# A change to a kernel

A Trainium2 kernel in Tile. Each change is traced through the code before it is run; then its result is given, and at the end why.

## The inputs

From the reference program:

~~~python
kernel_name = 'mk_xattn_ffn_d1_seqx_r2_9b4629'
~~~

The reference program's inputs, by name, type and shape:

~~~text
x: float32 [8, 1024, 512]
ctx_768: float32 [8, 64, 384]
L0_xattn_Wq: float32 [512, 512]
L0_xattn_Wk: float32 [384, 512]
L0_xattn_Wv: float32 [384, 512]
L0_xattn_Wo: float32 [512, 512]
L0_xattn_bo: float32 [512]
L0_ffn_w_gate: float32 [2048, 512]
L0_ffn_w_up: float32 [2048, 512]
L0_ffn_w_down: float32 [512, 2048]
~~~

## The kernel

This version passes the check below. Parts that the changes do not touch are left out, as marked.

~~~python
from contextlib import ExitStack
import concourse.bass as bass
import concourse.tile as tile
from concourse import mybir
from concourse.bass import ts
from concourse.masks import make_identity
from concourse._compat import with_exitstack
F32 = mybir.dt.float32
BF16 = mybir.dt.bfloat16
U16 = mybir.dt.uint16
FP8 = mybir.dt.float8e4
AF = mybir.ActivationFunctionType
ALU = mybir.AluOpType
AX = mybir.AxisListType
PSUM = bass.MemoryType.PSUM
ET = mybir.EngineType
ALL = {ET.PE, ET.Activation, ET.DVE, ET.Pool, ET.SP}
P = 128
HEADS = 8
EPS = 1e-5
CLIP = 1e-5
MAGIC = 12582912.0
# ... lines 23 to 37 left out
):
    nc = tc.nc
    B, S, D = x.shape
    L, C = context.shape[1:]
    FF = w_gate.shape[0]
    ND = D // P
    NC = C // P
    NF = FF // P
    NS = FF // 512
    BL = B * L
    NT = S // P
    NQ = NT // 2
    NU = B * NT
    LEAD = 6
    HALF = FF // 2
    assert D == 512 and L * 2 == P and D == HEADS * 64 and BL == 512
    const = ctx.enter_context(tc.tile_pool(name="const", bufs=1))
    apool = ctx.enter_context(tc.tile_pool(name="apool", bufs=1))
    small = ctx.enter_context(tc.tile_pool(name="small", bufs=4))
    fpool = ctx.enter_context(tc.tile_pool(name="fpool", bufs=2))
    psum = ctx.enter_context(tc.tile_pool(name="psum", bufs=1, space=PSUM))
    ctx.enter_context(tc.manual_schedule(engines=ALL))
    rounds = {"product": [6, 7], "bank": [0, 1, 2, 3, 4, 5], "x": [6], "z": [7], "y": [7]}
    def next_bank(kind, name):
        n = rounds[kind].pop(0)
        rounds[kind].append(n)
        return psum.tile([P, 512], F32, tag=f"bank_{n}", name=name)
    def product(name):
        return next_bank("product", name)
    def bank(name):
        return next_bank("bank", name)
    def transposed(name):
        return bank(name).rearrange("p (n m) -> p n m", n=ND)
    ident = const.tile([P, P], F32, name="ident")
    make_identity(nc, ident)
    magic = const.tile([P, 1], F32, name="magic")
    nc.vector.memset(magic, MAGIC)
    minus_magic = const.tile([P, 1], F32, name="minus_magic")
    nc.vector.memset(minus_magic, -MAGIC)
    neg_half = const.tile([P, 3], F32, name="neg_half")
    nc.gpsimd.memset(neg_half, -0.5)
    wq_t = const.tile([P, ND, D], F32, name="wq_t")
    wo_sb = const.tile([P, ND, D], F32, name="wo_sb")
    bo_sb = const.tile([P, D], F32, name="bo_sb")
    k_t = const.tile([P, ND, BL], F32, name="k_t")
    v_t = const.tile([P, ND, BL], F32, name="v_t")
    wg_t = const.tile([P, NF, ND // 2, P], U16, name="wg_t")
    arena = const.tile([P, 2 * ND * FF], BF16, name="arena")
# ... lines 86 to 92 left out
    )
    def every_other(pairs, e):
        return pairs.bitcast(FP8).rearrange("p (m e) -> p e m", e=2)[:, e]
    def in_chunks(whole):
        return whole.rearrange("q (c p e) -> q c e p", p=P, e=2)
    def as_chunks(row):
        return row.rearrange("q (c e p) -> q c e p", p=P, e=2)
    score_rooms = [const.tile([P, ND, 512], F32, name=f"score_w_{i}") for i in range(3)]
    value_rooms = [const.tile([P, ND, D], F32, name=f"value_w_{i}") for i in range(3)]
    x_room = const.tile([P, 12 * D], F32, name="x_room")
    ones = x_room[:, 10 * D :][:, :P]
    nc.vector.memset(ones, 1.0)
    ln_room = const.tile([P, 4 * D], F32, name="ln_room")
    room = const.tile([P, 6 * D * 2], F32, name="room")
    h_rooms = [room[:, ts(i, 2 * D)] for i in range(3)]
    hq_rooms = [room[:, 6 * D + i * D :][:, :D].bitcast(BF16) for i in range(2)]
# ... lines 109 to 112 left out
    LATE = NU - 10
# ... lines 114 to 116 left out
    w_step = const.tile([P, 3], F32, name="w_step")
    w_scale = const.tile([P, 3], F32, name="w_scale")
    x_in = x.rearrange("b (p q r) d -> b q p r d", p=P, q=NQ)
    x_out = out.rearrange("b (p q r) d -> b q p r d", p=P, q=NQ)
    x_tiles = {}
    def load_x(pair):
        t = x_room[:, ts(pair % 6, 2 * D)].rearrange("p (r d) -> p r d", r=2)
        nc.sync.dma_start(out=t, in_=x_in[pair // NQ, pair % NQ])
        x_tiles[pair] = t
    def x_tile(i):
        return x_tiles[i // 2][:, i % 2, :]
    at = 0
    def early(*shape):
        nonlocal at
        n = 2 * shape[0] * shape[1]
        t = arena[:, at : at + n].bitcast(F32).rearrange("p (n d) -> p n d", n=shape[0])
        at += n
        return t
# ... lines 135 to 139 left out
    def transpose_context(c):
        held["context", c] = pt = transposed(f"ctx_tp_{c}")
        for k in range(NC):
            n, d = (0, k) if c == NC else (1 + k, c)
            nc.tensor.transpose(pt[:, k, :], ctx_sb[:, n, ts(d, P)], ident)
    def copy_context(c, copy):
        frm = held["context", c][:, :NC, :]
        if c == NC:
            copy(ctx_t[:, :, : 2 * L], frm)
        else:
            copy(ctx_t[:, c, 2 * L :], frm.rearrange("p n m -> p (n m)"))
    early_cols, late_cols = slice(0, 2 * L), slice(2 * L, BL)
    def project_context(w_sb, j, cols, name):
        pm = bank(f"{name}_{j}")[:, : cols.stop - cols.start]
        for c in range(NC):
            nc.tensor.matmul(
                pm, lhsT=w_sb[:, c, ts(j, P)], rhs=ctx_t[:, c, cols],
                start=(c == 0), stop=(c == NC - 1),
            )
        held[name, j] = pm
    def copy_projected(to, j, cols, name, copy):
        copy(to[:, j, cols], held[name, j])
    def transpose_wq(j):
        held["wq", j] = pt = transposed(f"wq_tp_{j}")
        for n in range(ND):
            nc.tensor.transpose(pt[:, n, :], wq_sb[:, n, ts(j, P)], ident)
    def centre_wq(j):
        row = held["wq", j].rearrange("p n m -> p (n m)")
        st = small.tile([P, 6], F32, tag="st", name=f"st_wq_{j}")
        nc.vector.bn_stats(st, row)
        mv = small.tile([P, 2], F32, tag="mv", name=f"mv_wq_{j}", bufs=8)
        nc.vector.bn_aggr(mv, st)
        nc.vector.tensor_scalar(wq_t[:, j, :], row, mv[:, 0:1], 0.125, ALU.subtract, ALU.mult)
    score_w, value_w = {}, {}
    held = {}
    def score_products(two, c):
        for b in (2 * two, 2 * two + 1):
            score_w[b] = score_rooms[b % 3]
        pm = [bank(f"score_ps_{two}_{c}_{h}") for h in range(2)]
# ... lines 179 to 185 left out
        held["score", c] = pm
    def score_copies(two, c, h, copy):
        frm = held["score", c][h].rearrange("p (j b l) -> p b j l", j=ND, b=2)
        for b in range(2):
            to = score_w[2 * two + b][:, c, :].rearrange("p (j h l) -> p h j l", j=ND, h=2)
            copy(to[:, h], frm[:, b])
    def value_products(two, j):
        for b in (2 * two, 2 * two + 1):
            value_w[b] = value_rooms[b % 3]
        pm = [bank(f"value_ps_{two}_{j}_{h}") for h in range(2)]
        for h in range(2):
            rows = slice(64 * h, 64 * h + 64)
            nc.tensor.matmul(
                pm[h], lhsT=v_t[rows, j, ts(two, 2 * L)], rhs=wo_sb[rows, j, :],
                start=True, stop=True,
            )
        held["value", j] = pm
    def value_copies(two, j, h, copy):
        for b in range(2):
            to = value_w[2 * two + b][64 * h : 64 * h + 64, j, :]
            frm = held["value", j][h][64 * b : 64 * b + 64, :]
            if j == 0 and h == 0:
                nc.vector.tensor_tensor(to, frm, bo_sb[64 * b : 64 * b + 64, :], ALU.add)
            else:
                copy(to, frm)
    def mean_var(src, name, to=None):
        st = small.tile([P, 6], F32, tag="st", name=f"st_{name}")
        nc.vector.bn_stats(st, src)
        if to is None:
            to = small.tile([P, 2], F32, tag="mv", name=f"mv_{name}", bufs=8)
        nc.vector.bn_aggr(to, st)
        return to
    def inverse_std(var, name):
        n = var.shape[1]
        ve = small.tile([P, n], F32, tag=f"ve_{n}", name=f"ve_{name}")
        nc.gpsimd.tensor_scalar(ve, var, EPS, 1.0, ALU.add, ALU.mult)
        rs = small.tile([P, n], F32, tag=f"rs_{n}", name=f"rs_{name}", bufs=8)
        nc.gpsimd.tensor_tensor(rs, ve, neg_half[:, :n], ALU.pow)
        return rs
    def norm_stats(*tiles):
        tiles = [t for t in tiles if t]
        n = len(tiles)
        mv = small.tile([P, n, 2], F32, tag=f"mv_{n}", name=f"mv_{tiles[0].name}", bufs=8)
        for i, t in enumerate(tiles):
            t.x = x_tile(t.i)
            t.mv = mean_var(t.x, t.name, mv[:, i, :])
        rs = inverse_std(mv[:, :, 1], tiles[0].name)
        for i, t in enumerate(tiles):
            t.rs = rs[:, i : i + 1]
    def act_scale(am, steps, name, dq=None):
        step = small.tile([P, 1], F32, tag="step", name=f"step_{name}")
        nc.vector.tensor_scalar(step, am, CLIP, 1.0 / 127.0, ALU.max, ALU.mult)
        scale = small.tile([P, 1], F32, tag="scale", name=f"scale_{name}")
        nc.vector.reciprocal(scale, step)
        if dq is None:
            dq = small.tile([P, 2], F32, tag="dq", name=f"dq_{name}")
        n = steps.shape[1]
        nc.vector.tensor_scalar(dq[:, :n], steps, step, None, ALU.mult)
        return scale, dq
    def split(src, name, room):
        halves = apool.tile([P, 2, D], U16, tag=f"{room}2", name=f"split_{name}")
        nc.gpsimd.tensor_copy(halves, src.bitcast(U16).rearrange("p (d h) -> p h d", h=2))
        halves_t = apool.tile([P, 2 * ND, P], U16, tag=f"{room}2_t", name=f"split_t_{name}")
        nc.sync.dma_start_transpose(out=halves_t, in_=halves.rearrange("p h d -> p (h d)"))
        return halves_t
    def join(copy, halves_t, name):
        whole = apool.tile(
            [P, ND, P], F32, tag=f"{name[0]}_t", name=f"{name[0]}_t_{name}", bufs=2
        )
        copy(
            whole.rearrange("p c t -> p (c t)").bitcast(U16).rearrange("p (m h) -> p h m", h=2),
            halves_t.rearrange("p (h c) t -> p h (c t)", h=2),
        )
        return whole
    class Attention:
        def __init__(self, i):
            self.i, self.b, self.name = i, i // NT, f"a{i}"
        def transpose_x(self):
            self.x = x_tile(self.i)
            self.pt = transposed(f"x_tp_{self.name}")
            for c in range(ND):
                nc.tensor.transpose(self.pt[:, c, :], self.x[:, ts(c, P)], ident)
        def copy_x(self):
            self.x_t = apool.tile([P, ND, P], F32, tag="x_t", name=f"x_t_{self.name}", bufs=2)
            nc.scalar.copy(self.x_t, self.pt)
        def split_x(self):
            self.x = x_tile(self.i)
            self.x2_t = split(self.x, f"x_{self.name}", "x")
        def join_x(self):
            self.x_t = join(nc.scalar.copy, self.x2_t, f"x_{self.name}")
        def split_p(self, room="p"):
            self.p2_t = split(self.p.rearrange("p h l -> p (h l)"), f"p_{self.name}", room)
        def join_p(self, copy):
            self.p_t = join(copy, self.p2_t, f"p_{self.name}")
        def scores(self, chunks):
            if chunks[0] == 0:
                self.pm = product(f"scores_{self.name}")
            for c in chunks:
                nc.tensor.matmul(
                    self.pm, lhsT=self.x_t[:, c, :], rhs=score_w[self.b][:, c, :],
                    start=(c == 0), stop=(c == ND - 1),
                )
        def new_p(self):
            self.p = apool.tile([P, HEADS, L], F32, tag="p", name=f"p_{self.name}", bufs=2)
        def less_maximum(self, scores=None):
            if scores is None:
                scores = self.pm.rearrange("p (h l) -> p h l", h=HEADS)
                self.new_p()
            pm = scores
            mx = small.tile([P, HEADS], F32, tag="mx", name=f"mx_{self.name}")
            nc.vector.tensor_reduce(mx, pm, AX.X, ALU.max)
            nc.vector.tensor_tensor(
                self.p, pm, mx.unsqueeze(2).to_broadcast([P, HEADS, L]), ALU.subtract
            )
        def exponentials(self):
            nc.scalar.activation(self.p, self.p, AF.Exp, scale=self.rs)
        def sums(self):
            sm = small.tile([P, HEADS], F32, tag="sm", name=f"sm_{self.name}")
            nc.vector.tensor_reduce(sm, self.p, AX.X, ALU.add)
            self.rc = small.tile([P, HEADS], F32, tag="rc", name=f"rc_{self.name}")
            nc.vector.reciprocal(self.rc, sm)
        def probabilities(self):
            rc = self.rc.unsqueeze(2).to_broadcast([P, HEADS, L])
            nc.gpsimd.tensor_tensor(self.p, self.p, rc, ALU.mult)
        def transpose_p(self):
            self.pt = transposed(f"p_tp_{self.name}")
            p = self.p.rearrange("p h l -> p (h l)")
            for j in range(ND):
                nc.tensor.transpose(self.pt[:, j, :], p[:, ts(j, P)], ident)
        def copy_p(self):
            self.p_t = apool.tile([P, ND, P], F32, tag="p_t", name=f"p_t_{self.name}", bufs=2)
            nc.scalar.copy(self.p_t, self.pt)
        def output(self, chunks):
            if chunks[0] == 0:
                self.pm = product(f"attn_{self.name}")
            for j in chunks:
                nc.tensor.matmul(
                    self.pm, lhsT=self.p_t[:, j, :], rhs=value_w[self.b][:, j, :],
                    start=(j == 0), stop=(j == ND - 1),
                )
        def residual(self):
            nc.vector.tensor_tensor(self.x, self.pm, self.x, ALU.add)
    def block(w, i, j):
        return w[:, ts(i, 2), ts(j, 2 * P)]
    def weight_sums(w, sums, which=(1, 3, 2, 4)):
        w11, w12, w21, w22 = (block(w, i, j) for i in range(2) for j in range(2))
        for n in which:
            to, plus, less = {
                1: (sums[0], w12, w11), 2: (sums[1], w22, sums[0]),
                3: (w12, w22, w12), 4: (sums[2], w21, sums[1]),
            }[n]
            nc.gpsimd.tensor_tensor(to, plus, less, ALU.subtract)
    class Seven:
        def __init__(self, name, lefts, w, sums):
            self.name, self.lefts, self.w, self.sums, self.banks = name, lefts, w, sums, {}
        def left(self, t, i):
            return self.lefts[t][:, ts(i, 2), :]
        def add(self):
            p11, p12, p21, p22 = (self.left(t, i) for t in range(2) for i in range(2))
            s1, s2, s3, s4 = block_sums
            nc.gpsimd.tensor_tensor(s1, p21, p22, ALU.add)
            nc.gpsimd.tensor_tensor(s2, s1, p11, ALU.subtract)
            nc.gpsimd.tensor_tensor(s3, p11, p21, ALU.subtract)
            nc.gpsimd.tensor_tensor(s4, p12, s2, ALU.subtract)
        def product(self, which):
            s1, s2, s3, s4 = block_sums
            p, w, first = {
                "x1": (self.left(0, 0), block(self.w, 0, 0), True),
                "x2": (s2, self.sums[1], False),
                "x3": (s3, block(self.w, 0, 1), False),
                "x4": (self.left(1, 1), self.sums[2], False),
                "z1": (s1, self.sums[0], True),
                "z2": (s4, block(self.w, 1, 1), False),
                "y": (self.left(0, 1), block(self.w, 1, 0), True),
            }[which]
            if first:
                self.banks[which[0]] = next_bank(which[0], f"{which[0]}_{self.name}")
            pm = self.banks[which[0]][:, : 2 * P]
            for c in range(2):
                nc.tensor.matmul(
                    pm, lhsT=p[:, c, :], rhs=w[:, c, :], start=first and c == 0,
                    stop=c == 1, skip_group_check=not first,
                )
            return pm
    class Pair:
        def __init__(self, i):
            self.tiles = att[2 * i], att[2 * i + 1]
            self.b, self.name = self.tiles[0].b, f"pair{i}"
        def start_scores(self):
            lefts = [t.x_t for t in self.tiles]
            self.seven = Seven(f"s_{self.name}", lefts, score_w[self.b], score_sums)
        def start_output(self):
            lefts = [t.p_t for t in self.tiles]
            self.seven = Seven(f"o_{self.name}", lefts, value_w[self.b], value_sums)
# ... lines 380 to 382 left out
        }
        def scores(self, which):
            pm = self.seven.product(which)
            if which == "y":
                for t in self.tiles:
                    t.new_p()
            t, n = self.places[which]
            to = self.tiles[t].p.rearrange("p h l -> p (h l)")[:, ts(n, 2 * P)]
            if which in ("y", "x2", "z1", "x4"):
                return lambda: nc.scalar.copy(to, pm)
            return lambda: nc.vector.tensor_tensor(to, to, pm, ALU.add)
        def output(self, which):
            pm = self.seven.product(which)
            t, n = self.places[which]
            to = self.tiles[t].x[:, ts(n, 2 * P)]
            return lambda: nc.vector.tensor_tensor(to, to, pm, ALU.add)
    class FeedForward:
        def __init__(self, i):
            self.i, self.name = i, f"f{i}"
            self.last = i == NU - 1
        def normalise(self):
            self.ln = ln_room[:, ts(self.i % 2, D)]
            nc.vector.tensor_scalar(
                self.ln, self.x, self.mv[:, 0:1], self.rs, ALU.subtract, ALU.mult
            )
        def scale_x(self):
            am = small.tile([P, 1], F32, tag="am", name=f"am_x_{self.name}")
            nc.vector.tensor_reduce(am, self.ln, AX.X, ALU.max, apply_absolute_value=True)
            late = late_dq[:, ts(self.i % 8, 2)] if self.i >= LATE else None
            self.scale, self.dq = act_scale(am, w_step[:, 0:2], f"x_{self.name}", late)
        def quantise_x(self):
            self.round_x()
            self.shrink_x()
            self.turn_x()
        def round_x(self):
            nc.scalar.activation(self.ln, self.ln, AF.Identity, bias=magic, scale=self.scale)
        def shrink_x(self):
            self.xq = fpool.tile([P, D], BF16, tag="xq", name=f"xq_{self.name}", bufs=1)
            nc.gpsimd.tensor_scalar(
                as_chunks(self.xq), in_chunks(self.ln), -MAGIC, 1.0, ALU.add, ALU.mult
            )
        def turn_x(self):
            if self.i >= LATE:
                self.xq_t = late_xq_t[:, ts(self.i % 8, ND), :]
            else:
                self.xq_t = fpool.tile([P, ND, P], BF16, tag="xq_t", name=f"xq_t_{self.name}")
            nc.sync.dma_start_transpose(out=self.xq_t, in_=self.xq)
        def gate_up(self, s):
            if s == 0:
                self.h, self.ps = [], {}
                n = 4 if self.last else 2
                self.am = small.tile([P, n], F32, tag="am_h", name=f"am_h_{self.name}")
            if s % 2 == 0:
                self.h.append(h_rooms[(2 * self.i + s // 2) % 3])
            pg = bank(f"g_{self.name}_{s}")
            pu = bank(f"u_{self.name}_{s}")
            for ps, w_t in ((pg, wg_t), (pu, wu_t)):
                for c in range(ND):
                    rhs = w_t[:, ts(s, 4), c // 2, :].bitcast(FP8)
                    nc.tensor.matmul(
                        ps, lhsT=self.xq_t[:, c, :],
                        rhs=rhs.rearrange("p n (f e) -> p n e f", e=2)[:, :, c % 2],
                        start=(c == 0), stop=(c == ND - 1),
                    )
            self.ps[s] = pg, pu
        def intermediate(self, s):
            self.gated(s)
            self.largest(s)
        def gated(self, s):
            pg, pu = self.ps[s]
            h = self.h[s // 2]
            sg = ln_room[:, 2 * D + s % 2 * D :][:, :D]
            nc.scalar.activation(sg, pg, AF.Silu, scale=self.dq[:, 0:1])
            nc.vector.scalar_tensor_tensor(
                h[:, ts(s % 2, 512)], pu, self.dq[:, 1:2], sg, ALU.mult, ALU.mult
            )
        def largest(self, s):
            h = self.h[s // 2]
            if self.last:
                part = h[:, ts(s % 2, 512)]
                nc.vector.tensor_reduce(
                    self.am[:, s : s + 1], part, AX.X, ALU.max, apply_absolute_value=True
                )
            elif s % 2 == 1:
                nc.vector.tensor_reduce(
                    self.am[:, s // 2 : s // 2 + 1], h, AX.X, ALU.max, apply_absolute_value=True
                )
        def scale_h(self):
            am = small.tile([P, 1], F32, tag="am", name=f"am_{self.name}")
            nc.vector.tensor_reduce(am, self.am, AX.X, ALU.max)
            self.scale, self.dq = act_scale(am, w_step[:, 2:3], f"h_{self.name}")
        def quantise_h(self, i):
            self.hq_t = hq_t_rooms[self.i % 2]
            h, hq = self.h[i], hq_rooms[i]
            nc.scalar.activation(h, h, AF.Identity, bias=magic, scale=self.scale)
            nc.gpsimd.tensor_scalar(as_chunks(hq), in_chunks(h), -MAGIC, 1.0, ALU.add, ALU.mult)
            nc.sync.dma_start_transpose(out=self.hq_t[:, ts(i, NF // 2), :], in_=hq)
        def output(self):
            pm = product(f"down_{self.name}")
            for f in range(NF):
                nc.tensor.matmul(
                    pm, lhsT=self.hq_t[:, f, :], rhs=every_other(wd_t[:, f // 2, :], f % 2),
                    start=(f == 0), stop=(f == NF - 1),
                )
            nc.vector.scalar_tensor_tensor(
                self.x, pm, self.dq[:, 0:1], self.x, ALU.mult, ALU.add
            )
            pair = self.i // 2
            if self.i == NU - 2:
                nc.sync.dma_start(out=x_out[pair // NQ, pair % NQ][:, 0, :], in_=self.x)
            elif self.i % 2 == 1:
                nc.sync.dma_start(out=x_out[pair // NQ, pair % NQ], in_=x_tiles[pair])
        def quantise_h_last(self):
            self.hq_t = last_hq_t
            h = self.h[0]
            for q in range(2):
                nc.scalar.activation(
                    h[:, ts(q, 512)], h[:, ts(q, 512)], AF.Identity, bias=magic, scale=self.scale
                )
            nc.vector.tensor_scalar(self.h[1], self.h[1], self.scale, MAGIC, ALU.mult, ALU.add)
            nc.vector.tensor_scalar(
                as_chunks(hq_rooms[1]), in_chunks(self.h[1]), -MAGIC, 1.0, ALU.add, ALU.mult
            )
            for q in range(2):
                nc.gpsimd.tensor_scalar(
                    as_chunks(hq_rooms[0][:, ts(q, 512)]), in_chunks(h[:, ts(q, 512)]),
                    -MAGIC, 1.0, ALU.add, ALU.mult,
                )
            for i in (1, 0):
                nc.sync.dma_start_transpose(
                    out=self.hq_t[:, ts(i, NF // 2), :], in_=hq_rooms[i]
                )
        def output_last(self):
            pm = [product(f"down_{self.name}_{n}")[:, : D // 2] for n in range(2)]
            halves = list(range(NF // 2, NF)), list(range(NF // 2))
            for part in halves:
                for n in range(2):
                    for f in part:
                        rhs = every_other(wd_t[:, f // 2, ts(n, D // 2)], f % 2)
                        nc.tensor.matmul(
                            pm[n], lhsT=self.hq_t[:, f, :], rhs=rhs,
                            start=(f == halves[0][0]), stop=(f == halves[1][-1]),
                        )
            pair = self.i // 2
            for n in range(2):
                x = self.x[:, ts(n, D // 2)]
                nc.vector.scalar_tensor_tensor(x, pm[n], self.dq[:, 0:1], x, ALU.mult, ALU.add)
                nc.sync.dma_start(
                    out=x_out[pair // NQ, pair % NQ][:, 1, ts(n, D // 2)], in_=x
                )
    weights = [(w_gate, wg_t), (w_up, wu_t), (w_down, wd_t)]
    chunks = {}
# ... lines 535 to 549 left out
        chunks[i, c] = t
    sums = [small.tile([P, 4], F32, tag=f"wsum_{i}", name=f"wsum_{i}", bufs=1) for i in range(3)]
    unused = arena[:, 6 * NC * D :][:, :2048]
    def chunk_sum(n, on_scalar):
        i, c = divmod(n, 4)
        t, to = chunks[i, c], sums[i][:, c : c + 1]
        if on_scalar:
            nc.scalar.activation(unused, t, AF.Abs, accum_out=to)
        else:
            nc.vector.tensor_reduce(to, t, AX.X, ALU.add, apply_absolute_value=True)
    def weight_total(i):
        held["total", i] = small.tile([P, 1], F32, tag="wtot", name=f"wtot_{i}")
        nc.vector.tensor_reduce(held["total", i], sums[i], AX.X, ALU.add)
    def spread_total(i):
        held["mean", i] = pm = bank(f"wtot_ps_{i}")
        nc.tensor.matmul(pm[:, 0:1], lhsT=ones, rhs=held["total", i], start=True, stop=True)
    def weight_scale(i):
        nc.vector.tensor_scalar(
            w_step[:, i : i + 1], held["mean", i][:, 0:1], 1.0 / (FF * D), CLIP, ALU.mult, ALU.max
        )
        nc.vector.reciprocal(w_scale[:, i : i + 1], w_step[:, i : i + 1])
    rounded_by = {}
    def part(n):
        return chunks[n // 8, n % 8 // 2][:, ts(n % 2, 1024)]
    def round_half(n, where):
        scale = w_scale[:, n // 8 : n // 8 + 1]
        rounded_by[n] = where
        if where == "a":
            nc.scalar.activation(part(n), part(n), AF.Identity, bias=magic, scale=scale)
        else:
            engine = nc.vector if where == "v" else nc.gpsimd
            engine.tensor_scalar(part(n), part(n), scale, MAGIC, ALU.mult, ALU.add)
    def shrink_half(n):
        tag = ("x2", "p2", "x2_t", "p2_t")[n % 4]
        held["half", n] = wq = apool.tile([P, 2 * D], BF16, tag=tag, name=f"wq_{n}")
        if rounded_by[n] == "a":
            nc.gpsimd.tensor_scalar(wq, part(n), -MAGIC, 1.0, ALU.add, ALU.mult)
        else:
            held["half", n] = signs = wq[:, :D].bitcast(FP8)
            nc.scalar.activation(signs, part(n), AF.Sign, bias=minus_magic, saturate=False)
    def clip_half(n):
        wq = held["half", n]
        clipped = apool.tile([P, 2 * D], FP8, tag="clipped", name=f"clipped_{n}", bufs=2)
        held["half", n] = clipped
        nc.vector.tensor_scalar(clipped, wq, -1.0, 1.0, ALU.max, ALU.min, saturate=False)
    def turn_half(n):
        i, c, g = n // 8, n % 8 // 2, n % 2
        w_t = weights[i][1]
        if i < 2:
            to = w_t[:, 4 * c + 2 * g :][:, :2].rearrange("p n c f -> p (n c) f")
        else:
            to = w_t[:, ts(g, 4), ts(c, P)]
        nc.sync.dma_start_transpose(out=to, in_=held["half", n].bitcast(U16))
    att = [Attention(i) for i in range(NU)]
    ffn = [FeedForward(i) for i in range(NU)]
    both = list(range(ND // 2)), list(range(ND // 2, ND))
    every = list(range(ND))
    rows = context.rearrange("b l c -> (b l) c").rearrange("(n p) c -> p n c", p=P)
    first_loads = [
        (ctx_sb[:, :1, :], rows[:, :1, :]),
# ... lines 610 to 616 left out
    copies = {"a": nc.scalar.copy, "v": nc.vector.tensor_copy}
    def ffn_stats(part):
        f = ffn[0]
        if part == "a":
            f.x = x_tile(0)
            f.mv = mean_var(f.x, f.name)
        elif part == "b":
            f.rs = inverse_std(f.mv[:, 1:2], f.name)
        elif part == "c":
            f.normalise()
            f.scale_x()
        else:
            {"d": f.round_x, "e": f.shrink_x, "f": f.turn_x}[part]()
    def keep(table, i, value):
        table[i] = value
    means = {}
    kinds = {
        "load": lambda n: nc.sync.dma_start(out=first_loads[n][0], in_=first_loads[n][1]),
        "load_x": load_x,
        "chunk": load_chunk,
        "context": transpose_context,
        "copy_context": lambda c, e: copy_context(c, copies[e]),
        "wq": transpose_wq,
        "centre_wq": centre_wq,
        "k": lambda j: project_context(wk_sb, j, early_cols, "k"),
        "copy_k": lambda j, e: copy_projected(k_t, j, early_cols, "k", copies[e]),
        "v": lambda j: project_context(wv_sb, j, early_cols, "v"),
        "copy_v": lambda j, e: copy_projected(v_t, j, early_cols, "v", copies[e]),
        "k_late": lambda j: project_context(wk_sb, j, late_cols, "k_late"),
        "copy_k_late": lambda j, e: copy_projected(k_t, j, late_cols, "k_late", copies[e]),
        "v_late": lambda j: project_context(wv_sb, j, late_cols, "v_late"),
        "copy_v_late": lambda j, e: copy_projected(v_t, j, late_cols, "v_late", copies[e]),
        "score": lambda c: score_products(0, c),
        "score_copies": lambda c, e: score_copies(0, c, "va".index(e), copies[e]),
        "value": lambda j: value_products(0, j),
        "value_copies": lambda j, e: value_copies(0, j, "va".index(e), copies[e]),
        "mean_var": lambda i: keep(means, i, mean_var(x_tile(i), f"a{i}")),
# ... lines 654 to 663 left out
        "attend": lambda i: att[i].output(every),
        "residual": lambda i: att[i].residual(),
        "sum": lambda n, e: chunk_sum(n, e == "a"),
        "total": weight_total,
        "spread": spread_total,
        "scale": weight_scale,
        "round": round_half,
        "shrink": shrink_half,
        "clip": clip_half,
        "turn": turn_half,
        "ffn": ffn_stats,
    }
    order = """
        load.0 load.1 load.2 load.6 load_x.0 load.3 chunk.0 chunk.1 chunk.2 chunk.3 context.3
        load.4 load.5 copy_context.3.v load_x.1 chunk.4 k.2 k.0 copy_k.2.v k.1 copy_k.0.a k.3
        copy_k.1.v wq.1 copy_k.3.v wq.2 centre_wq.1 wq.3 context.1 context.2 copy_context.1.a
        context.0 centre_wq.2 copy_context.2.a transpose_x.0 copy_context.0.a copy_x.0
        centre_wq.3 wq.0 chunk.5 chunk.6 chunk.7 mean_var.0 load_x.2 v.1 centre_wq.0 v.0
        inverse_std.0 copy_v.1.a v.3 sum.0.a v_late.1 copy_v.3.v mean_var.1 copy_v.0.v
        inverse_std.1 score.3 sum.1.v score.1 score_copies.3.a k_late.0 score_copies.1.a
        score_copies.3.v sum.2.a score_copies.1.v copy_v_late.1.v copy_k_late.0.v score.0
        sum.3.a score.2 score_copies.0.v k_late.3 score_copies.2.v score_copies.2.a total.0
        score_copies.0.a spread.0 v_late.2 copy_k_late.3.a scale.0 round.0.v round.5.a
        round.6.g value.3 mean_var.3 round.4.g shrink.0 round.2.v v_late.3 inverse_std.3
        value_copies.3.a turn.0 value_copies.3.v round.3.a value.0 mean_var.2 sum.4.a scores.0
        value_copies.0.v inverse_std.2 copy_v_late.2.v sum.5.a round.1.v copy_v_late.3.v
        transpose_x.1 maximum.0 sum.6.a v.2 k_late.1 copy_v.2.a sum.7.v exp.0 v_late.0
        copy_x.1 value_copies.0.a scores.1 sums.0 shrink.1 total.1 copy_v_late.0.v
        probabilities.0 mean_var.5 shrink.2 turn.1 copy_k_late.1.v inverse_std.5 round.7.a
        mean_var.4 turn.2 transpose_p.0 transpose_x.2 shrink.3 maximum.1 value.2 copy_p.0
        chunk.8 copy_x.2 inverse_std.4 chunk.9 spread.1 value.1 clip.3 shrink.4 scale.1 turn.3
        scores.2 value_copies.2.a value_copies.1.v round.13.g turn.4 exp.1 shrink.5
        value_copies.2.v value_copies.1.a round.9.g clip.5 shrink.6 transpose_x.3 sums.1
        round.14.g turn.5 attend.0 copy_x.3 maximum.2 probabilities.1 round.12.a turn.6
        round.8.g sum.9.v exp.2 shrink.7 round.15.a scores.3 round.10.g shrink.8 clip.7
        chunk.10 sums.2 round.11.g turn.7 shrink.9 residual.0 probabilities.2 transpose_p.1
        ffn.a shrink.10 chunk.11 transpose_x.4 k_late.2 maximum.3 copy_p.1 copy_x.4 sum.10.v
        exp.3 attend.1 turn.9 shrink.11 turn.8 copy_k_late.2.a sums.3 turn.11 sum.8.v sum.11.a
        probabilities.3 transpose_p.2 turn.10 scores.4 shrink.12 copy_p.2 total.2 residual.1
        shrink.13 clip.12 turn.12 transpose_x.5 maximum.4 shrink.14 spread.2 turn.13 copy_x.5
        scale.2 shrink.15 attend.2 round.21.a round.17.v turn.14 round.16.g clip.15 exp.4
        load_x.3 round.20.g round.22.v turn.15 shrink.16 sums.4 round.18.g transpose_p.3
        turn.16 shrink.17 residual.2 scores.5 ffn.b copy_p.3 round.19.g turn.17 mean_var.6
        shrink.18 probabilities.4 ffn.c turn.18 shrink.19 attend.3 inverse_std.6 round.23.g
        shrink.20 turn.19 maximum.5 ffn.d turn.20 shrink.21 exp.5 transpose_p.4 residual.3
        ffn.e transpose_x.6 copy_p.4 clip.21 ffn.f copy_x.6 sums.5 attend.4 shrink.22 turn.21
        probabilities.5 shrink.23 turn.22 turn.23 residual.4
    """
    for entry in order.split():
        kind, n, *on = entry.split(".")
        kinds[kind](int(n) if n.isdigit() else n, *on)
    load_x(4)
    weight_sums(score_w[1], score_sums)
    weight_sums(value_w[0], value_sums, (1, 2))
    def quantised(k):
        if k < NU - 11:
            return [k + 1]
        late = {11: [10, 9], 10: [8], 9: [7], 8: [6, 5], 6: [4, 3], 5: [2], 4: [1]}
        return [NU - i for i in late.get(NU - k, [])]
    def downs(k):
        late = NU - 7
        if k < late:
            return [k - 1] if k > 0 else []
        return {late: [], NU - 1: [NU - 3, NU - 2], NU: [NU - 1]}.get(k, [k - 2])
    pairs = [Pair(i) for i in range(NU // 2)]
    FIRST = NT // 2
    for k in range(NU + 1):
        f = ffn[k] if k < NU else None
        quant, extra = ([ffn[i] for i in quantised(k)] + [None, None])[:2]
        alone = att[k + LEAD] if k < 2 else None
        even = k % 2 == 0
        after = att[k + LEAD + 2] if k + LEAD + 2 < NU else None
        scored = pairs[(k + LEAD) // 2] if even and FIRST <= (k + LEAD) // 2 < NU // 2 else None
        soft = pairs[(k + LEAD - 1) // 2] if not even and FIRST <= (k + LEAD - 1) // 2 < NU // 2 else None
        joined = pairs[(k + LEAD - 2) // 2] if even and FIRST <= (k + LEAD - 2) // 2 < NU // 2 else None
        done = pairs[(k + 3) // 2] if not even and 3 <= k < NU - 6 else None
        if k == NU - 6:
            done = pairs[-1]
        if k == 0:
            prev = att[LEAD - 1]
            prev.transpose_p()
            prev.copy_p()
            att[LEAD + 1].transpose_x()
            norm_stats(att[LEAD + 1], quant, after)
        elif (k == 1 or even and k != 2 or k > NU - 6) and k != NU - 6 and quant:
            norm_stats(quant, extra, after)
        b, at = divmod(k + LEAD + 2, NT)
        rounding = [0, 1] if k > 0 and f else []
        def round_next(n):
            for i in rounding[:n]:
                ffn[k - 1].quantise_h(i)
            del rounding[:n]
# ... lines 756 to 758 left out
        if after and even and k != 2:
            after.split_x()
        def part(which):
            if scored:
                return scored.scores(which)
            return done.output(which) if done else lambda: None
# ... lines 765 to 838 left out
        if scored:
            t = scored.tiles[0]
            t.less_maximum(t.p)
        if f:
            f.largest(1)
        if extra:
            extra.normalise()
        if not even and 5 + k // 2 < NU // 2:
            load_x(5 + k // 2)
        if f:
            f.gate_up(2)
            f.intermediate(2)
        part("x4")()
        if after and even:
            after.join_x()
        if scored:
            t = scored.tiles[1]
            t.less_maximum(t.p)
        if extra:
            extra.scale_x()
        if f:
            f.gate_up(3)
            f.gated(3)
        if k in (0, 2):
            att[LEAD + k // 2].join_p(nc.gpsimd.tensor_copy)
        if joined and k < NU - 6:
            joined.tiles[1].join_p(nc.gpsimd.tensor_copy)
        if quant and not early:
            quant.quantise_x()
        if soft:
            soft.tiles[0].join_p(nc.scalar.copy)
            soft.tiles[1].split_p("px"[k == NU - 7])
            if k == NU - 7:
                soft.tiles[1].join_p(nc.gpsimd.tensor_copy)
        if even and 2 <= k < NU - 6 or k == NU - 7:
            following = pairs[(k + 5) // 2]
            following.start_output()
            following.seven.add()
        elif not even and k < NU - 8:
            following = pairs[(k + LEAD + 1) // 2]
            following.start_scores()
            following.seven.add()
        if extra:
            extra.quantise_x()
        if k == NU - 7:
            norm_stats(ffn[k + 3], ffn[k + 4])
        ready = list(scored.tiles) if scored else [att[LEAD + 1]] if k == 1 else []
        if ready:
            nc.scalar.preload_act_table(AF.Exp)
            for t in ready:
                t.exponentials()
            nc.scalar.preload_act_table(AF.Silu)
        if f:
            f.largest(3)
        if k == 1:
            alone.sums()
            alone.probabilities()
            alone.split_p()
        if after and even:
            att[after.i + 1].split_x()
        if at == 0 and 0 < k and b < B:
            weight_sums(score_w[b], score_sums)
        if f:
            f.scale_h()
            if f.last:
                f.quantise_h_last()
        if k + LEAD < NU:
            two, at = divmod(k + LEAD, 2 * NT)
            if two + 1 < B // 2:
                if 8 <= at < 12:
                    score_products(two + 1, at - 8)
                    for h in range(2):
                        score_copies(two + 1, at - 8, h, nc.scalar.copy)
                elif 12 <= at:
                    value_products(two + 1, at - 12)
                    for h in range(2):
                        value_copies(two + 1, at - 12, h, nc.scalar.copy)
        for i in downs(k):
            if i == NU - 1:
                ffn[i].output_last()
            else:
                ffn[i].output()
_INS = [
    "x", "ctx_768", "L0_xattn_Wq", "L0_xattn_Wk", "L0_xattn_Wv", "L0_xattn_Wo", "L0_xattn_bo",
    "L0_ffn_w_gate", "L0_ffn_w_up", "L0_ffn_w_down",
]
_OUTS = [((8, 1024, 512), "float32")]
def kernel(**inputs):
    import numpy as _np
# ... lines 928 to 930 left out
    from concourse.bass_utils import run_bass_kernel_spmd as _run
    nc = _bacc.Bacc("TRN2", target_bir_lowering=False, num_devices=1)
    arrays, args = {}, []
    for name in _INS:
        a = _np.ascontiguousarray(inputs[name])
        arrays[f"in_{name}_dram"] = a
        args.append(nc.dram_tensor(f"in_{name}_dram", a.shape, _mybir.dt.from_np(a.dtype), kind="ExternalInput").ap())
    for i, (shape, dtype) in enumerate(_OUTS):
        dt = _mybir.dt.from_np(_np.dtype(dtype))
        args.append(nc.dram_tensor(f"out_{i}_dram", shape, dt, kind="ExternalOutput").ap())
# ... lines 941 to 946 left out
~~~

## The check

Each version is built for the chip and then run in the instruction-level simulator with its race detector on. The run must end, and the outputs must be finite and agree with the reference within bounds. A version can fail by a data race, a semaphore race, a deadlock, NaN or inf, wrong values, a read of memory that it has not written, or a refusal by the build. The simulator fills memory that was never written with NaN and refuses most reads of bytes that still belong to an earlier tile. Tile gives a tile its slot at its first write; tiles of one tag take their slots in the order in which the code first writes them, while other ready work may be reordered; a deadlock over slots is found when the kernel is built.

## Change 1, to the kernel above

~~~diff
--- before.py
+++ after.py
@@ -57,7 +57,7 @@
     fpool = ctx.enter_context(tc.tile_pool(name="fpool", bufs=2))
     psum = ctx.enter_context(tc.tile_pool(name="psum", bufs=1, space=PSUM))
     ctx.enter_context(tc.manual_schedule(engines=ALL))
-    rounds = {"product": [6, 7], "bank": [0, 1, 2, 3, 4, 5], "x": [6], "z": [7], "y": [7]}
+    rounds = {"product": [6, 7], "bank": [0, 1, 2, 3, 4], "weights": [5], "x": [6], "z": [7], "y": [7]}
     def next_bank(kind, name):
         n = rounds[kind].pop(0)
         rounds[kind].append(n)
@@ -70,6 +70,8 @@
         return bank(name).rearrange("p (n m) -> p n m", n=ND)
     ident = const.tile([P, P], F32, name="ident")
     make_identity(nc, ident)
+    ident_b = const.tile([P, P], BF16, name="ident_b")
+    nc.vector.tensor_copy(ident_b, ident)
     magic = const.tile([P, 1], F32, name="magic")
     nc.vector.memset(magic, MAGIC)
     minus_magic = const.tile([P, 1], F32, name="minus_magic")
@@ -150,13 +152,18 @@
             copy(ctx_t[:, c, 2 * L :], frm.rearrange("p n m -> p (n m)"))
     early_cols, late_cols = slice(0, 2 * L), slice(2 * L, BL)
     def project_context(w_sb, j, cols, name):
-        pm = bank(f"{name}_{j}")[:, : cols.stop - cols.start]
+        new = product if (name, j) in (("k_late", 0), ("k_late", 3)) else bank
+        pm = new(f"{name}_{j}")[:, : cols.stop - cols.start]
         for c in range(NC):
             nc.tensor.matmul(
                 pm, lhsT=w_sb[:, c, ts(j, P)], rhs=ctx_t[:, c, cols],
                 start=(c == 0), stop=(c == NC - 1),
             )
         held[name, j] = pm
+    def keep_busy(n):
+        pm = product("busy")
+        for _ in range(n):
+            nc.tensor.matmul(pm[:, :P], lhsT=ones, rhs=ones, start=True, stop=True)
     def copy_projected(to, j, cols, name, copy):
         copy(to[:, j, cols], held[name, j])
     def transpose_wq(j):
@@ -242,21 +249,17 @@
         n = steps.shape[1]
         nc.vector.tensor_scalar(dq[:, :n], steps, step, None, ALU.mult)
         return scale, dq
-    def split(src, name, room):
-        halves = apool.tile([P, 2, D], U16, tag=f"{room}2", name=f"split_{name}")
-        nc.gpsimd.tensor_copy(halves, src.bitcast(U16).rearrange("p (d h) -> p h d", h=2))
-        halves_t = apool.tile([P, 2 * ND, P], U16, tag=f"{room}2_t", name=f"split_t_{name}")
-        nc.sync.dma_start_transpose(out=halves_t, in_=halves.rearrange("p h d -> p (h d)"))
-        return halves_t
-    def join(copy, halves_t, name):
-        whole = apool.tile(
-            [P, ND, P], F32, tag=f"{name[0]}_t", name=f"{name[0]}_t_{name}", bufs=2
-        )
-        copy(
-            whole.rearrange("p c t -> p (c t)").bitcast(U16).rearrange("p (m h) -> p h m", h=2),
-            halves_t.rearrange("p (h c) t -> p h (c t)", h=2),
-        )
-        return whole
+    def turn_chunks(to, chunks, name, copy):
+        n = len(chunks)
+        pt = bank(f"turn_tp_{name}").bitcast(BF16)[:, : n * P].rearrange("p (n m) -> p n m", n=n)
+        for c, chunk in enumerate(chunks):
+            nc.tensor.transpose(pt[:, c, :], chunk, ident_b)
+        copy(to, pt)
+    later = []
+    def turn_now():
+        for turn in later:
+            turn()
+        later.clear()
     class Attention:
         def __init__(self, i):
             self.i, self.b, self.name = i, i // NT, f"a{i}"
@@ -269,14 +272,15 @@
             self.x_t = apool.tile([P, ND, P], F32, tag="x_t", name=f"x_t_{self.name}", bufs=2)
             nc.scalar.copy(self.x_t, self.pt)
         def split_x(self):
-            self.x = x_tile(self.i)
-            self.x2_t = split(self.x, f"x_{self.name}", "x")
+            pass
         def join_x(self):
-            self.x_t = join(nc.scalar.copy, self.x2_t, f"x_{self.name}")
-        def split_p(self, room="p"):
-            self.p2_t = split(self.p.rearrange("p h l -> p (h l)"), f"p_{self.name}", room)
-        def join_p(self, copy):
-            self.p_t = join(copy, self.p2_t, f"p_{self.name}")
+            self.transpose_x()
+            self.copy_x()
+        def split_p(self, room=None):
+            pass
+        def join_p(self, copy=None):
+            self.transpose_p()
+            self.copy_p()
         def scores(self, chunks):
             if chunks[0] == 0:
                 self.pm = product(f"scores_{self.name}")
@@ -426,7 +430,9 @@
                 self.xq_t = late_xq_t[:, ts(self.i % 8, ND), :]
             else:
                 self.xq_t = fpool.tile([P, ND, P], BF16, tag="xq_t", name=f"xq_t_{self.name}")
-            nc.sync.dma_start_transpose(out=self.xq_t, in_=self.xq)
+            chunks = [self.xq[:, ts(c, P)] for c in range(ND)]
+            to = self.xq_t
+            later.append(lambda: turn_chunks(to, chunks, f"xq_{self.name}", nc.scalar.copy))
         def gate_up(self, s):
             if s == 0:
                 self.h, self.ps = [], {}
@@ -476,7 +482,9 @@
             h, hq = self.h[i], hq_rooms[i]
             nc.scalar.activation(h, h, AF.Identity, bias=magic, scale=self.scale)
             nc.gpsimd.tensor_scalar(as_chunks(hq), in_chunks(h), -MAGIC, 1.0, ALU.add, ALU.mult)
-            nc.sync.dma_start_transpose(out=self.hq_t[:, ts(i, NF // 2), :], in_=hq)
+            chunks = [hq[:, ts(f, P)] for f in range(NF // 2)]
+            to, copy = self.hq_t[:, ts(i, NF // 2), :], (nc.scalar.copy, nc.vector.tensor_copy)[i]
+            later.append(lambda: turn_chunks(to, chunks, f"hq_{self.name}_{i}", copy))
         def output(self):
             pm = product(f"down_{self.name}")
             for f in range(NF):
@@ -509,8 +517,10 @@
                     -MAGIC, 1.0, ALU.add, ALU.mult,
                 )
             for i in (1, 0):
-                nc.sync.dma_start_transpose(
-                    out=self.hq_t[:, ts(i, NF // 2), :], in_=hq_rooms[i]
+                turn_chunks(
+                    self.hq_t[:, ts(i, NF // 2), :],
+                    [hq_rooms[i][:, ts(f, P)] for f in range(NF // 2)], f"hq_{self.name}_{i}",
+                    (nc.scalar.copy, nc.vector.tensor_copy)[i],
                 )
         def output_last(self):
             pm = [product(f"down_{self.name}_{n}")[:, : D // 2] for n in range(2)]
@@ -585,21 +595,37 @@
         if rounded_by[n] == "a":
             nc.gpsimd.tensor_scalar(wq, part(n), -MAGIC, 1.0, ALU.add, ALU.mult)
         else:
-            held["half", n] = signs = wq[:, :D].bitcast(FP8)
-            nc.scalar.activation(signs, part(n), AF.Sign, bias=minus_magic, saturate=False)
+            nc.scalar.activation(wq, part(n), AF.Sign, bias=minus_magic)
     def clip_half(n):
-        wq = held["half", n]
-        clipped = apool.tile([P, 2 * D], FP8, tag="clipped", name=f"clipped_{n}", bufs=2)
-        held["half", n] = clipped
-        nc.vector.tensor_scalar(clipped, wq, -1.0, 1.0, ALU.max, ALU.min, saturate=False)
+        pass
     def turn_half(n):
         i, c, g = n // 8, n % 8 // 2, n % 2
         w_t = weights[i][1]
+        wq = held["half", n]
+        pt = next_bank("weights", f"w_tp_{n}").bitcast(BF16)
         if i < 2:
-            to = w_t[:, 4 * c + 2 * g :][:, :2].rearrange("p n c f -> p (n c) f")
+            src = wq.rearrange("q (r k p e) -> q r k e p", r=2, k=ND // 2, e=2)
+            pt = pt.rearrange("p (r k e f) -> p r k e f", r=2, k=ND // 2, e=2)
+            for r in range(2):
+                for k in range(ND // 2):
+                    for e in range(2):
+                        nc.tensor.transpose(pt[:, r, k, e, :], src[:, r, k, e, :], ident_b)
+            to = w_t[:, 4 * c + 2 * g :][:, :2].rearrange("p n c f -> p (n c f)")
+            to = to.bitcast(FP8).rearrange("p (x f e) -> p x f e", x=2 * (ND // 2), e=2)
+            pt = pt.rearrange("p r k e f -> p (r k) e f")
         else:
-            to = w_t[:, ts(g, 4), ts(c, P)]
-        nc.sync.dma_start_transpose(out=to, in_=held["half", n].bitcast(U16))
+            src = wq.rearrange("q (k p e) -> q k e p", k=4, e=2)
+            pt = pt.rearrange("p (k e d) -> p k e d", k=4, e=2)
+            for k in range(4):
+                for e in range(2):
+                    nc.tensor.transpose(pt[:, k, e, :], src[:, k, e, :], ident_b)
+            to = w_t.rearrange("p f d -> p (f d)").bitcast(FP8)
+            to = to.rearrange("p (f d e) -> p f d e", f=NF // 2, e=2)
+            to = to[:, ts(g, 4), ts(c, P), :]
+        for e in range(2):
+            nc.vector.tensor_scalar(
+                to[:, :, :, e], pt[:, :, e, :], -1.0, 1.0, ALU.max, ALU.min, saturate=False
+            )
     att = [Attention(i) for i in range(NU)]
     ffn = [FeedForward(i) for i in range(NU)]
     both = list(range(ND // 2)), list(range(ND // 2, ND))
@@ -627,12 +653,14 @@
             f.scale_x()
         else:
             {"d": f.round_x, "e": f.shrink_x, "f": f.turn_x}[part]()
+            turn_now()
     def keep(table, i, value):
         table[i] = value
     means = {}
     kinds = {
         "load": lambda n: nc.sync.dma_start(out=first_loads[n][0], in_=first_loads[n][1]),
         "load_x": load_x,
+        "busy": keep_busy,
         "chunk": load_chunk,
         "context": transpose_context,
         "copy_context": lambda c, e: copy_context(c, copies[e]),
@@ -674,14 +702,14 @@
         "ffn": ffn_stats,
     }
     order = """
-        load.0 load.1 load.2 load.6 load_x.0 load.3 chunk.0 chunk.1 chunk.2 chunk.3 context.3
-        load.4 load.5 copy_context.3.v load_x.1 chunk.4 k.2 k.0 copy_k.2.v k.1 copy_k.0.a k.3
+        load.0 load.1 load.2 load.6 load_x.0 load.3 chunk.0 chunk.1 chunk.2 chunk.3 busy.7 context.3
+        load.4 load.5 copy_context.3.v load_x.1 chunk.4 busy.8 k.2 k.0 copy_k.2.v k.1 copy_k.0.a k.3
         copy_k.1.v wq.1 copy_k.3.v wq.2 centre_wq.1 wq.3 context.1 context.2 copy_context.1.a
         context.0 centre_wq.2 copy_context.2.a transpose_x.0 copy_context.0.a copy_x.0
-        centre_wq.3 wq.0 chunk.5 chunk.6 chunk.7 mean_var.0 load_x.2 v.1 centre_wq.0 v.0
+        k_late.0 centre_wq.3 wq.0 chunk.5 chunk.6 chunk.7 mean_var.0 load_x.2 v.1 centre_wq.0 v.0 copy_k_late.0.v
         inverse_std.0 copy_v.1.a v.3 sum.0.a v_late.1 copy_v.3.v mean_var.1 copy_v.0.v
-        inverse_std.1 score.3 sum.1.v score.1 score_copies.3.a k_late.0 score_copies.1.a
-        score_copies.3.v sum.2.a score_copies.1.v copy_v_late.1.v copy_k_late.0.v score.0
+        inverse_std.1 score.3 copy_v_late.1.v sum.1.v score.1 score_copies.3.a score_copies.1.a
+        score_copies.3.v sum.2.a score_copies.1.v score.0
         sum.3.a score.2 score_copies.0.v k_late.3 score_copies.2.v score_copies.2.a total.0
         score_copies.0.a spread.0 v_late.2 copy_k_late.3.a scale.0 round.0.v round.5.a
         round.6.g value.3 mean_var.3 round.4.g shrink.0 round.2.v v_late.3 inverse_std.3
@@ -703,15 +731,16 @@
         shrink.13 clip.12 turn.12 transpose_x.5 maximum.4 shrink.14 spread.2 turn.13 copy_x.5
         scale.2 shrink.15 attend.2 round.21.a round.17.v turn.14 round.16.g clip.15 exp.4
         load_x.3 round.20.g round.22.v turn.15 shrink.16 sums.4 round.18.g transpose_p.3
-        turn.16 shrink.17 residual.2 scores.5 ffn.b copy_p.3 round.19.g turn.17 mean_var.6
-        shrink.18 probabilities.4 ffn.c turn.18 shrink.19 attend.3 inverse_std.6 round.23.g
-        shrink.20 turn.19 maximum.5 ffn.d turn.20 shrink.21 exp.5 transpose_p.4 residual.3
-        ffn.e transpose_x.6 copy_p.4 clip.21 ffn.f copy_x.6 sums.5 attend.4 shrink.22 turn.21
+        turn.16 shrink.17 residual.2 scores.5 ffn.b copy_p.3 round.19.g turn.17
+        shrink.18 probabilities.4 ffn.c turn.18 shrink.19 attend.3 round.23.g
+        shrink.20 turn.19 maximum.5 mean_var.6 inverse_std.6 ffn.d turn.20 shrink.21 transpose_p.4 copy_p.4 exp.5
+        residual.3 ffn.e transpose_x.6 clip.21 ffn.f copy_x.6 sums.5 attend.4 shrink.22 turn.21
         probabilities.5 shrink.23 turn.22 turn.23 residual.4
     """
     for entry in order.split():
         kind, n, *on = entry.split(".")
         kinds[kind](int(n) if n.isdigit() else n, *on)
+    rounds["bank"].append(5)
     load_x(4)
     weight_sums(score_w[1], score_sums)
     weight_sums(value_w[0], value_sums, (1, 2))
@@ -735,7 +764,6 @@
         after = att[k + LEAD + 2] if k + LEAD + 2 < NU else None
         scored = pairs[(k + LEAD) // 2] if even and FIRST <= (k + LEAD) // 2 < NU // 2 else None
         soft = pairs[(k + LEAD - 1) // 2] if not even and FIRST <= (k + LEAD - 1) // 2 < NU // 2 else None
-        joined = pairs[(k + LEAD - 2) // 2] if even and FIRST <= (k + LEAD - 2) // 2 < NU // 2 else None
         done = pairs[(k + 3) // 2] if not even and 3 <= k < NU - 6 else None
         if k == NU - 6:
             done = pairs[-1]
@@ -848,6 +876,7 @@
         if f:
             f.gate_up(2)
             f.intermediate(2)
+        turn_now()
         part("x4")()
         if after and even:
             after.join_x()
@@ -859,17 +888,14 @@
         if f:
             f.gate_up(3)
             f.gated(3)
-        if k in (0, 2):
-            att[LEAD + k // 2].join_p(nc.gpsimd.tensor_copy)
-        if joined and k < NU - 6:
-            joined.tiles[1].join_p(nc.gpsimd.tensor_copy)
+        turn_now()
+        if k == 0:
+            alone.join_p()
         if quant and not early:
             quant.quantise_x()
         if soft:
-            soft.tiles[0].join_p(nc.scalar.copy)
-            soft.tiles[1].split_p("px"[k == NU - 7])
-            if k == NU - 7:
-                soft.tiles[1].join_p(nc.gpsimd.tensor_copy)
+            for t in soft.tiles:
+                t.join_p()
         if even and 2 <= k < NU - 6 or k == NU - 7:
             following = pairs[(k + 5) // 2]
             following.start_output()
@@ -893,7 +919,7 @@
         if k == 1:
             alone.sums()
             alone.probabilities()
-            alone.split_p()
+            alone.join_p()
         if after and even:
             att[after.i + 1].split_x()
         if at == 0 and 0 < k and b < B:
@@ -918,6 +944,7 @@
                 ffn[i].output_last()
             else:
                 ffn[i].output()
+        turn_now()
 _INS = [
     "x", "ctx_768", "L0_xattn_Wq", "L0_xattn_Wk", "L0_xattn_Wv", "L0_xattn_Wo", "L0_xattn_bo",
     "L0_ffn_w_gate", "L0_ffn_w_up", "L0_ffn_w_down",
~~~

### Trace

1. The hunks in order.
- `rounds`: "bank" becomes 0-4 and "weights" is [5].
- `ident_b`: new BF16 [P, P], 256 bytes per partition.
- `project_context`: k_late 0 and 3 take banks 6/7. `keep_busy` is new.
- `split`/`join` (DMA transposes, tags x2, p2, x2_t, p2_t) go. `turn_chunks`, `later` and `turn_now` arrive.
- `join_x`/`join_p` become PE transposes plus ScalarE copies.
- `turn_x`, `quantise_h`: turns are deferred. `quantise_h_last`: turns run at once.
- `shrink_half` writes BF16 signs, `clip_half` is empty, and `turn_half` uses PE into bank_5 and clips on VectorE.
- `order` is edited, and `rounds["bank"].append(5)` follows it.
- The main loop loses `joined`, gains three `turn_now` calls, and moves `join_p`.

2. Weight layout. A half is 1024 columns. Before, 512 U16 pairs were transposed, so block x, row p, byte e held column 256x+2p+e. Now `"q (r k p e) -> q r k e p"` gives column 512r+256k+2p+e, and x=(r k). The destination `"p (x f e) -> p x f e"` places e as the low or high byte, which is the same map. For w_down, k=4 gives 256k+2p+e, written to f-block 4g+k, column c*128+q, byte e; the old target was `w_t[:, ts(g, 4), ts(c, P)]`. Shapes on both sides are [P, 4, 128]. Eight transposes of 128 BF16 columns make 1024, exactly the 2 KiB bank.

3. Values and operands. Sign yields -1, 0 or 1, so clipping leaves it alone; an "a" half is clipped during evacuation. The PSUM page of the Trainium skill says a 2-byte transpose lands properly with unit step and even, word-aligned runs, and each run here is 128 elements at a 256-byte multiple. VectorE reads PSUM at any dtype and writes SBUF here. Input, identity and output are all BF16. `ident_b` is written from `ident` before any use.

4. Does five-bank rotation trap PE? By hand: context.3 0, k.2 1, k.0 2, k.1 3, k.3 4, wq.1 0, wq.2 1, wq.3 2, context.1 3, context.2 4, context.0 0, transpose_x.0 1, wq.0 2, v.1 3, v.0 4, v.3 0, v_late.1 1, score.3 2/3, score.1 4/0, score.0 1/2, score.2 3/4, spread.0 0, v_late.2 1, value.3 2/3, v_late.3 4, value.0 0/1. Every reader precedes reuse until the last: value.0's second product needs bank 1, but `copy_v_late.2.v` is written later in the order. This needs following.

5. PE stops at value.0, h=1, until VectorE runs `copy_v_late.2.v`. Ahead of it on VectorE stand turn.0's clips, `value_copies.3.v`, `mean_var.2` and `value_copies.0.v`. The last reads bank 0, written by value.0, h=0, already issued. The clips need turn.0's transposes, ahead of value.0 on PE. Their input is shrink.0 on ScalarE, fed by `round.0.v`, which is earlier on VectorE. None needs a later PE instruction, so there is a stall and no cycle.

6. The rest of the rotation: transpose_x.1 2, v.2 3, k_late.1 4, v_late.0 0, transpose_p.0 1, transpose_x.2 2, value.2 3/4, spread.1 0, value.1 1/2, transpose_x.3 3, transpose_p.1 4, transpose_x.4 0, k_late.2 1, transpose_p.2 2, transpose_x.5 3, spread.2 4, transpose_p.3 0, transpose_p.4 1, transpose_x.6 2, ffn.f 3. Each prior reader stands earlier: for example value.0's `.a` copy precedes transpose_p.0, and scale.1 precedes transpose_x.4. Bank 5 is evacuated inside each `turn_half`.

7. Banks 6/7: busy.7 takes 6, busy.8 takes 7, k_late.0 6, k_late.3 7, scores.0 6. Both k_late copies stand before scores.0. `ones` is memset before busy, and its region of `x_room` belongs to pair 5, loaded only in the main loop. k_late.0 now follows `copy_context.0.a`, the last late context block. The two busy tiles share a name; nothing printed reads them or keys on it.

8. Half tiles: tags rotate by n%4. turn.0 stands before shrink.4, turn.7 before shrink.11, and turn.8 before shrink.12. The middle group is turned 9, 8, 11, 10, still ahead of shrink.12 to shrink.15 as their tags require. The final trips shrink.22 and shrink.23 follow turn.18 and turn.19.

9. Deferred closures: `to` and `chunks` are locals of each call, so no loop variable goes stale. An ffn's xq turned at the end of iteration k is used by `gate_up` at k+1 or later. `quantise_h` of ffn[k-1] comes through `round_next`; its call sites are in left-out lines, and none is printed after `f.intermediate(2)`. The following `turn_now` fills `hq_t` before `downs(k)`. At k=63, ffn 62 is turned so, ffn 63 turns directly, and `output_last` comes at k=64.

10. `xq` has one slot. With NU=64, extra exists at k=53, 56 and 58. If `early` (left out) is false there, extra's xq is written before quant's turn in program order. GpSimd then waits for PE at the final `turn_now`. Between them PE has only `downs` outputs: `two + 1 < B // 2` is false from k=42 on. At k=53 that is ffn 52, whose hq was already turned. ScalarE's extra.round_x precedes the turn's copy and does not need that slot. PE reaches the transposes and frees the slot; no cycle closes.

11. `join_p`: att[6] at k=0 stands where its old join stood. att[7] joins at k=1 right after `probabilities`, before `start_output` at k=2. At k=3 soft is pair 4, joined after `part("x4")`, when pair 3's output has used both p_t slots; pair 4 starts at k=4. At k=57 pair 31 is joined and then started. p was already complete at this place, since the old line split tile 1 here. `join_x` sets `self.x` through `transpose_x`, so an empty `split_x` loses nothing.

12. Six banks in the main loop: `gate_up(2)` is consumed by `intermediate(2)`, turns and joins copy at once, and `gate_up(3)` is consumed by `gated(3)`. The printed reuse follows its readers. Removing `joined` leaves no printed use. Removing DMA transposes takes away only waits belonging to those transfers, and the buffers now pass through tracked tiles.

13. Forecast: no fault follows from the printed lines. The riskiest new access is value.0's second product taking bank 1 ahead of its reader; it closes because `value_copies.0.v` needs only bank 0. The single xq slot with `extra` comes second, and part of its surroundings is unseen. A pass is expected.

Verdict before the run: it passes the check (chance of passing: 75 in 100).

### Result

The version passed the check. It also gave the right result on a Trainium2 chip.

## Why change 1 passed

A near version deadlocked:

~~~text
DeadlockException: Deadlock detected!
Tile p_a9_1344 (needed by I-1390, InstTensorCopy from kernel.py::396) is waiting for a slot of tag 'p' of pool 'apool' (bufs=2); all of that tag's slots are held by p_a7_1199, p_a8_1343.
If the tiles on a line above must be live at the same time, raise bufs= for their tag or give some of them another tag.
  line 970, in kernel: with _tile.TileContext(nc) as tc:
~~~

From that version to this one:

~~~diff
--- before.py
+++ after.py
@@ -654,4 +654,5 @@
         else:
             {"d": f.round_x, "e": f.shrink_x, "f": f.turn_x}[part]()
+            turn_now()
     def keep(table, i, value):
         table[i] = value
@@ -764,5 +765,4 @@
         scored = pairs[(k + LEAD) // 2] if even and FIRST <= (k + LEAD) // 2 < NU // 2 else None
         soft = pairs[(k + LEAD - 1) // 2] if not even and FIRST <= (k + LEAD - 1) // 2 < NU // 2 else None
-        joined = pairs[(k + LEAD - 2) // 2] if even and FIRST <= (k + LEAD - 2) // 2 < NU // 2 else None
         done = pairs[(k + 3) // 2] if not even and 3 <= k < NU - 6 else None
         if k == NU - 6:
@@ -877,4 +877,5 @@
             f.gate_up(2)
             f.intermediate(2)
+        turn_now()
         part("x4")()
         if after and even:
@@ -888,15 +889,12 @@
             f.gate_up(3)
             f.gated(3)
-        if k in (0, 2):
-            att[LEAD + k // 2].join_p(nc.gpsimd.tensor_copy)
-        if joined and k < NU - 6:
-            joined.tiles[1].join_p(nc.gpsimd.tensor_copy)
+        turn_now()
+        if k == 0:
+            alone.join_p()
         if quant and not early:
             quant.quantise_x()
         if soft:
-            soft.tiles[0].join_p(nc.scalar.copy)
-            soft.tiles[1].split_p("px"[k == NU - 7])
-            if k == NU - 7:
-                soft.tiles[1].join_p(nc.gpsimd.tensor_copy)
+            for t in soft.tiles:
+                t.join_p()
         if even and 2 <= k < NU - 6 or k == NU - 7:
             following = pairs[(k + 5) // 2]
@@ -922,5 +920,5 @@
             alone.sums()
             alone.probabilities()
-            alone.split_p()
+            alone.join_p()
         if after and even:
             att[after.i + 1].split_x()
@@ -942,5 +940,4 @@
                     for h in range(2):
                         value_copies(two + 1, at - 12, h, nc.scalar.copy)
-        turn_now()
         for i in downs(k):
             if i == NU - 1:
@@ -948,4 +945,5 @@
             else:
                 ffn[i].output()
+        turn_now()
 _INS = [
     "x", "ctx_768", "L0_xattn_Wq", "L0_xattn_Wk", "L0_xattn_Wv", "L0_xattn_Wo", "L0_xattn_bo",
~~~

The place that could most easily have broken is the `p` tag, declared in `new_p` with `bufs=2`. At k=1 `alone` is att[7]. At k=2 `scored` is pair 4, and its "y" part calls `new_p` for a8 and a9. Before a9's first write, p_a7 must have had its last reader.

In this version that reader is `transpose_p`, inside the `alone.join_p()` placed right after `alone.probabilities()` at k=1. Both slots can then go to a8 and a9.

The near version kept `alone.split_p()` there, now an empty `pass`. Its transposes read p_a7 only at k=2, in `att[LEAD + k // 2].join_p(nc.gpsimd.tensor_copy)`, written after the scores parts. The message fits: p_a7 and p_a8 hold the slots, and p_a9's first write, a copy (likely `nc.scalar.copy(to, pm)` in `Pair.scores`), waits for a release written later under `manual_schedule`. A later release is not by itself a deadlock, as value.0's bank 1 in the passing version shows. Here the transposes of p_a7 stand on PE behind `f.gate_up(3)`, and the likely cycle is that PE waits there for banks which ScalarE frees only after that copy; part of that order is in left-out lines. The late `joined.tiles[1].join_p` has the same form for later pairs; that case alone was not run.

In the kernel before the change, `split_p` copied p into `halves` on GpSimd at k=1, so the late join needed only `p2_t`.

The deciding rule is that a tile takes a slot at first write and, when all of its tag's slots are held, needs the last use of a tile that holds one; the first part comes from the check's text, and the message shows which tiles held the slots.

The trace in hindsight. Step 11 came closest: it placed att[7]'s join "right after `probabilities`", the deciding line, but tested it against `start_output` and the p_t slots, never against tag `p` with `bufs=2`. Step 13 therefore named value.0's bank 1 as the riskiest access; the recounted rotation does give bank 1 there, and the pass settles it for the build and simulator. Steps 9, 10 and 12 rested partly on left-out lines (`round_next` calls, `early`, the middle of the loop); the pass settles the single `xq` slot without showing which way `early` went.

To carry over. When a copy that released a tile early is emptied and its consumer becomes the last reader, check for each slot-limited tag that this reader is written before the first write of the tile needing the slot, or, if it is written later, that neither it nor anything ahead of it on its engine waits for that write; here that is `p` with two slots.
